# A change to a kernel

A Trainium2 kernel in raw Bass. Each change is traced through the code before it is run; then its result is given, and at the end why.

## The inputs

From the reference program:

~~~python
kernel_name = 'mk_prb_d1_jaxref_r4_5d60d1'
~~~

The reference program's inputs, by name, type and shape:

~~~text
L0_attn_x: float32 [2, 4096, 512]
L0_attn_W_to_kv: float32 [128, 512]
L0_attn_W_compress: float32 [64, 128]
L0_attn_ln_gamma: float32 [64]
L0_attn_ln_beta: float32 [64]
L0_attn_W_q_comp: float32 [64, 64]
L0_attn_W_kv_comp: float32 [128, 64]
L0_attn_W_comp2lat: float32 [128, 64]
L0_attn_W_out_res: float32 [512, 128]
L0_attn_b_out_res: float32 [512]
L0_ffn_router_w: float32 [16, 512]
L0_ffn_gate_w: float32 [16, 512, 256]
L0_ffn_up_w: float32 [16, 512, 256]
L0_ffn_down_w: float32 [16, 256, 512]
L0_ffn_shared_gate_w: float32 [512, 512]
L0_ffn_shared_up_w: float32 [512, 512]
L0_ffn_shared_down_w: float32 [512, 512]
~~~

## The kernel

This version passes the check below. Parts that the changes do not touch are left out, as marked.

~~~python
from contextlib import ExitStack
import math
import numpy as np
import concourse.bass as bass
from concourse import mybir
F32 = mybir.dt.float32
F32R = mybir.dt.float32r
BF16 = mybir.dt.bfloat16
I32 = mybir.dt.int32
ALU = mybir.AluOpType
ACT = mybir.ActivationFunctionType
AX = mybir.AxisListType
P = 128
B, T, D = 2, 4096, 512
N = B * T
E, FE, FS = 16, 256, 512
C = 64
LAT = 128
GT = 4
GROUP = GT * P
NG = N // GROUP
KD = D // P
FC = FS // P
RT = P
AHEAD = 4
NRT = 2 * N // RT + E
# ... lines 27 to 29 left out
LN_EPS = 1e-5
# ... lines 31 to 35 left out
CA = C + 1
def value(ap):
    return ap.bitcast(F32)
# ... lines 39 to 41 left out
        mm = pe.matmul(dst, w, m, start=(first and i == 0), stop=(last and i == len(terms) - 1))
    return mm
def after(eng, sem, value):
    if isinstance(value, int) and value <= 0:
        return
    eng.wait_ge(sem, value)
def hold(eng, gate):
    eng.sem_inc(gate, 1)
def build(nc, x, w_kv, w_compT, gamma, beta, w_qk, w_qk_swap, w_vT, w_c2l, w_outT, b_out, routerT,
# ... lines 51 to 59 left out
    with ExitStack() as ctx:
        keep = lambda name, shape, dt: ctx.enter_context(nc.sbuf_tensor(name, shape, dt))
        ident = keep("ident", [P, P], F32)
# ... lines 63 to 73 left out
def prepare(nc, x, w_kv, w_compT, gamma, beta, w_qk, w_qk_swap, w_vT, b_out, routerT, sh_gate, sh_up,
# ... lines 75 to 77 left out
    with ctx:
        sb = lambda name, shape, dt=F32: ctx.enter_context(nc.sbuf_tensor(name, shape, dt))
        ps = lambda name: ctx.enter_context(nc.psum_tensor(name, [P, 512], F32))
        sem = lambda name: ctx.enter_context(nc.semaphore(name))
# ... lines 82 to 93 left out
        x4 = [sb(f"x4_{i}", [P, GT, D]) for i in range(2)]
        xn4 = sb("xn4", [P, GT, D])
        xb4 = [sb(f"xb4_{i}", [P, GT, D]) for i in range(2)]
        xT = [[sb(f"xT_{i}{c}", [P, KD, GROUP], F32R) for c in "hl"] for i in range(2)]
        cs = [sb(f"cs_{i}", [P, 2, GROUP]) for i in range(2)]
# ... lines 99 to 119 left out
        HT = NRT // 2
        half = sb("half", [P, 2, E]); spot = sb("spot", [P, 4, 2]); spoti = sb("spoti", [P, 2], I32)
        listed = xn4[:, 0, :].bitcast(I32).rearrange("p (c a b) -> p c a b", a=P, b=2); listf = xn4[:, 1, 0:2 * P].rearrange("p (c a) -> p c a", a=P)
        tile_p = sb("tile_p", [P, 2])
        tb = [ps("tb0"), ps("tb1")]
        lb, nb = ps("lb"), ps("nb")
# ... lines 126 to 132 stand in the diff
        lT_ev, lback_done, wqk_ev, ch_hi = sem("lT_ev"), sem("lback_done"), sem("wqk_ev"), sem("ch_hi")
        cT_done, ch_done, pos_done, pos_ev = sem("cT_done"), sem("ch_done"), sem("pos_done"), sem("pos_ev")
        qkv_done, qk_done, v_done, slot_done = sem("qkv_done"), sem("qk_done"), sem("v_done"), sem("slot_done")
        f_done, sg_done, h_done = sem("f_done"), sem("sg_done"), sem("h_done")
        d_done, d_ev = sem("d_done"), sem("d_ev")
# ... lines 138 to 144 stand in the diff
        st_xn, hi_done, split_done, ht_done, hh_done = sem("st_xn"), sem("hi_done"), sem("split_done"), sem("ht_done"), sem("hh_done")
# ... lines 146 to 148 left out
        cleared, t_hi = sem("cleared"), sem("t_hi")
        loads = [(ident[:, :], ident_in), (ht[:, :], w_kv), (wcT[:, :], w_compT),
# ... lines 151 to 157 left out
        CONSTS = 16 * len(loads)
        staged = (x4[1][:, :, :], xb4[1][:, :, :], xb4[0][:, :, :])
        x_g = x.rearrange("(g j p) d -> g p j d", j=GT, p=P)
        base_g = base_d.rearrange("(g j p) d -> g p j d", j=GT, p=P)
        xn_g = xn_d.rearrange("(g j p) d -> g p j d", j=GT, p=P)
        rope_g = rope
        def pick_g(ap, n):
            return ap[n] if isinstance(n, int) else ap[bass.ds(n, 1)].rearrange("o p j d -> p (o j) d")
        def pick_e(ap, n):
            return ap[n] if isinstance(n, int) else ap[bass.ds(n, 1)].rearrange("o a b -> (o a) b")
        def run(eng, first, step):
            first()
# ... lines 170 to 178 stand in the diff
        def known(n, number):
            return isinstance(n, int) and n == number
        def times(n, q):
# ... lines 182 to 198 stand in the diff
                    sp.dma_start(dst, src.rearrange("(k p) f -> p k f", p=P)).then_inc(weights_in, 16)
                sp.wait_ge(setup, 1)
                for part in range(3):
# ... lines 202 to 207 stand in the diff
                ew_k = ew[:, 0:2 * 2 * FE].rearrange("p (k a f) -> p k a f", a=2, f=FE)
# ... lines 209 to 212 left out
            def store_ew(n, c):
                sp.wait_ge(ew_lo, 2 * n + c + 1)
                hold(sp, sp_gate)
                dst = ew_d[n] if isinstance(n, int) else ew_d[bass.ds(n, 1)].rearrange("o p a c f -> (o p) a c f")
                for a in range(2):
                    sp.dma_start(dst[:, a, c, :], value(ewp[a][:, :])).then_inc(ew_st, 16)
            def store_xn(n):
                sp.wait_ge(xn_done, n + 1)
                hold(sp, sp_gate)
# ... lines 222 to 237 stand in the diff
                    sp.dma_start(pick_g(base_g, s), xb4[1 - q][:, :, :]).then_inc(st_base[1 - q], 16)
            def store_qkv(n, q):
                sp.wait_ge(qk_done, n + 1)
                sp.wait_ge(v_done, n + 1)
                hold(sp, sp_gate)
                cols = slice(n * GROUP, (n + 1) * GROUP) if isinstance(n, int) else bass.ds(n * GROUP, GROUP)
                sp.dma_start(q_d[:, cols], qks[q][0:C, :]).then_inc(st_qkv[q], 16)
                sp.dma_start(k_d[:, cols], qks[q][C:2 * C, :]).then_inc(st_qkv[q], 16)
                vdst = v_d[n] if isinstance(n, int) else v_d[bass.ds(n, 1)].rearrange("o p c -> (o p) c")
                sp.dma_start(vdst, vs[q][:, :, :].rearrange("p j c -> p (j c)")).then_inc(st_qkv[q], 16)
            run(sp, first, step)
            for q in range(2):
                sp.wait_ge(st_qkv[q], 48 * NG // 2)
                sp.wait_ge(st_base[q], 16 * NG // 2)
# ... lines 252 to 254 left out
        def _(pe):
            def shared_gu(s, q, f):
# ... lines 257 to 261 left out
                if f == 0:
                    pe.wait_ge(t_ev, 4 * s + 4)
                    if known(s, 0):
                        pe.wait_ge(split_done, 3)
                g, u = gb[2 * (f % 2)], gb[2 * (f % 2) + 1]
                for dst, w in ((g, wgp), (u, wup)):
                    mm = parts(pe, dst[:, :], [([a[:, k, f * P:(f + 1) * P] for a in w], [a[:, k, :] for a in xT[q]])
                                               for k in range(KD)])
                mm.then_inc(f_done, 1)
            def shared_down(s, j, ks=(0, FC)):
                pe.wait_ge(h_done, 4 * s + ks[1])
                mm = parts(pe, gb[j][:, :], [([a[:, k, j * P:(j + 1) * P] for a in h], [a[:, k, :] for a in wdp])
# ... lines 274 to 287 stand in the diff
                if known(n, 0):
                    pe.wait_ge(wc_ev, 3)
                mm = parts(pe, lb[0:C + E, :], [([a[:, k, :] for a in wcrp], [a[:, k, :] for a in xT[q]]) for k in range(KD)])
                mm.then_inc(l_done, 1)
            def logits_back(n):
                pe.wait_ge(lT_ev, n + 1)
                after(pe, qk_done, n)
                for j in range(GT):
                    mm = pe.transpose(nb[:, j * (C + E):(j + 1) * (C + E)], lT[:, j * P:(j + 1) * P], ident[0:C + E, 0:C + E])
                mm.then_inc(lback_done, 1)
            def turn_c(n):
                pe.wait_ge(cn_done, n + 1)
                hold(pe, pe_gate)
                for j in range(GT):
                    mm = pe.transpose(nb[:, j * P:(j + 1) * P], cn[:, j, :, :].rearrange("p a c -> p (a c)"), ident[:, :])
                mm.then_inc(cT_done, 1)
            def positions(n):
# ... lines 305 to 309 left out
                for i in range(GT):
                    mm = pe.matmul(lb[:, GT * E:(GT + 1) * E], ones[:, :], mask[:, i, :], start=(i == 0), stop=(i == GT - 1))
                mm.then_inc(pos_done, 1)
            def qkv(n):
# ... lines 314 to 316 left out
                for i, dst in enumerate((nb, tb[0])):
                    pe.matmul(dst[:, :], wqkp[0][:, i, :], chs[:, :], start=True, stop=False)
                    mm = pe.matmul(dst[:, :], wqkp[1][:, i, :], chs[:, :], start=False, stop=True)
                mm.then_inc(qkv_done, 1)
            def turn_tiles():
                pe.wait_ge(idx_done, 1)
                for c in range(2):
                    mm = pe.transpose(lb[0:1, c * HT:(c + 1) * HT], spot[0:HT, 0, c:c + 1], ident[0:HT, 0:HT])
                mm.then_inc(te_done, 1)
            def turn_numbers():
                pe.wait_ge(lf_done, 1)
                for c in range(2):
                    pe.transpose(nb[:, c * HT:(c + 1) * HT], listf[0:HT, c, :], ident[0:HT, 0:HT])
                    mm = pe.transpose(nb[:, NRT + c * HT:NRT + (c + 1) * HT], listed[0:HT, c, :, 1].bitcast(F32), ident[0:HT, 0:HT])
                mm.then_inc(li_done, 1)
            def first():
                pe.wait_ge(consts, CONSTS)
# ... lines 334 to 354 stand in the diff
                    turn_numbers()
# ... lines 356 to 358 left out
                if s is not None:
                    shared_down(s, 0, (0, FC - 1))
# ... lines 361 to 371 stand in the diff
            def silu(s, f):
                t = 4 * s + f
                act.wait_ge(f_done, t + 1)
                after(act, ht_done, t - 1)
                act.activation(sg[f % 2][:, :], gb[2 * (f % 2)][:, :], ACT.Silu).then_inc(sg_done, 1)
            def hidden_high(s, f):
                act.wait_ge(ht_done, 4 * s + f + 1)
                if f == 0:
                    after(act, d_done, 4 * s)
                act.copy(h[0][:, f, :], ht[:, :]).then_inc(hh_done, 1)
            def expert_high(n, c):
                act.wait_ge(ew_in, 96 * n + 48 * c + 48)
# ... lines 384 to 390 stand in the diff
                act.copy(lT[:, :], lb[0:C + E, :]).then_inc(lT_ev, 1)
# ... lines 392 to 395 left out
            def weights_high():
# ... lines 397 to 447 stand in the diff
                for j in range(GT):
                    i = dve.tensor_scalar(xn4[:, j, :], x4[q][:, j, :], mvx[:, j, 0:1], rsx[:, j:j + 1],
                                          ALU.subtract, ALU.mult)
                i.then_inc(xn_done, 1)
# ... lines 452 to 462 stand in the diff
                i.then_inc(mvc_done, 1)
            def choose(n):
                rev = rt[:, 0:GT, :]
                lg = lc[:, :, C:C + E]
# ... lines 467 to 473 stand in the diff
                    linked(n, o + 2)
                    dve.tensor_tensor(pb[:, :, :], eq[:, :, :], rev, ALU.mult).then_inc(chain, 1)
                    linked(n, o + 3)
                    dve.tensor_reduce(pick[:, c, :], pb[:, :, :], AX.X, ALU.max).then_inc(chain, 1)
                    linked(n, o + 4)
                    dve.tensor_tensor(oh[:, c, :, :], rev, wide(pick[:, c, :]), ALU.is_equal).then_inc(chain, 1)
                    linked(n, o + 5)
# ... lines 481 to 487 stand in the diff
                after(dve, w_done, n - 1)
                dve.tensor_tensor(gap[q][:, :], top[:, 1, :], top[:, 0, :], ALU.subtract).then_inc(gap_done, 1)
            def normed(n):
                dve.wait_ge(rsc_done, n + 1)
                for j in range(GT):
                    i = dve.tensor_scalar(cn[:, j, :, :], lc[:, j, 0:C].unsqueeze(1).broadcast_to([P, 2, C]),
                                          mvc[:, j, 0:1], rsc[:, j:j + 1], ALU.subtract, ALU.mult)
                i.then_inc(cn_done, 1)
            def scaled(n):
# ... lines 497 to 518 stand in the diff
                dve.tensor_copy(slot[q][:, :, :], slotf[:, :, :]).then_inc(slot_done, 1)
# ... lines 520 to 525 stand in the diff
                dve.wait_ge(cn_done, n + 1)
                dve.tensor_copy(vs[q][:, :, 0:C - 1], cn[:, :, 0, 0:C - 1]).then_inc(v_done, 1)
                dve.wait_ge(rope_done, n + 1)
                dve.tensor_tensor(qks[q][:, :], t1[:, :], t2[:, :], ALU.add).then_inc(qk_done, 1)
            def hidden(s, f):
                t = 4 * s + f
                dve.wait_ge(sg_done, t + 1)
                after(dve, h_done, t)
                dve.tensor_tensor(ht[:, :], gb[2 * (f % 2) + 1][:, :], sg[f % 2][:, :], ALU.mult).then_inc(ht_done, 1)
# ... lines 535 to 548 stand in the diff
            def added(s, q, j):
                if j == 0:
                    dve.wait_ge(xb_done, s + 1)
                dve.wait_ge(d_done, 4 * s + j + 1)
                dve.tensor_tensor(xb4[q][:, j, :], gb[j][:, :], xb4[q][:, j, :], ALU.add).then_inc(d_ev, 1)
            def first():
                dve.memset(ones[:, :], 1.0)
                dve.memset(zeros, 0.0)
                for i, number in enumerate((-0.5, -1.0, math.e)):
# ... lines 558 to 563 stand in the diff
                dve.tensor_copy(carry[:, :], rt[:, GT, :])
                dve.wait_ge(wc_done, 1)
                dve.tensor_copy(wcr[:, :, 0:C], nb[:, 0:KD * C].rearrange("p (k c) -> p k c", k=KD)).then_inc(wc_ev, 1)
# ... lines 567 to 569 left out
                dve.tensor_tensor(wcrp[1][:, :, :], wcr[:, :, :], value(wcrp[0][:, :, :]), ALU.subtract).then_inc(wc_ev, 1)
                dve.wait_ge(wc_ev, 3)
# ... lines 572 to 577 stand in the diff
                    dve.tensor_tensor(low[:, :, :], src, value(high[:, :, :]), ALU.subtract).then_inc(split_done, 1)
                dve.wait_ge(split_done, 3)
            links = [NG * LINKS]
            def link(i):
                links[0] += 1
                i.then_inc(chain, 1)
                dve.wait_ge(chain, links[0])
            def count_tiles():
                dve.wait_ge(xb_done, NG)
# ... lines 587 to 598 left out
            def find_rows():
                slots = slots_all[:, :, :].rearrange("p t c -> p (t c)")
# ... lines 601 to 622 left out
            def table_of_tiles():
# ... lines 624 to 627 left out
                link(dve.tensor_scalar(cnt[:, 4, :], cnt[:, 3, :], 1.0, None, ALU.add))
# ... lines 629 to 631 left out
            def numbers_of_tiles():
                dve.wait_ge(li_done, 1)
# ... lines 634 to 666 stand in the diff
                    scaled(n)
                    state_low(n)
                if s is not None:
                    hidden_low(s, 3)
                if n is None:
# ... lines 672 to 707 stand in the diff
                after(pool, scattered[q], times(n, q) * 8)
                hold(pool, pool_gate)
                pool.tensor_tensor(odds[:, 0, :], powers[:, 2, :], gap[q][:, :], ALU.pow).then_inc(odds_chain, 1)
                pool.wait_ge(odds_chain, 3 * n + 1)
                hold(pool, pool_gate)
                pool.tensor_scalar(odds[:, 1, :], odds[:, 0, :], 1.0, None, ALU.add).then_inc(odds_chain, 1)
# ... lines 714 to 717 left out
            def first():
                pool.wait_ge(setup, 1)
                root(0, 0, mvx, rsx, mvx_done, rsx_done)
# ... lines 721 to 727 stand in the diff
                pool.wait_ge(cleared, 48)
                hold(pool, pool_gate)
                for j in range(GT):
# ... lines 731 to 743 stand in the diff
            pool.wait_ge(idx_done, 1)
# ... lines 745 to 749 left out
def routed(nc, ew_d, xn_d, rows_out, ident, table, upto_tiles, ids_all, w_tiles):
    with ExitStack() as ctx:
        sb = lambda name, shape, dt=F32: ctx.enter_context(nc.sbuf_tensor(name, shape, dt))
        ps = lambda name: ctx.enter_context(nc.psum_tensor(name, [P, 512], F32))
        sem = lambda name: ctx.enter_context(nc.semaphore(name))
# ... lines 755 to 763 left out
        tb, gu, hb, db = [[ps(f"e{n}{i}") for i in range(2)] for n in ("tb", "gu", "hb", "db")]
        w_in, w_ready = pair("w_in"), sem("w_ready")
        rows_in, stored = [sem(f"rows_in{i}") for i in range(AHEAD)], pair("rstored")
        t_done, t_hi, t_lo = sem("et_done"), sem("et_hi"), sem("et_lo")
# ... lines 768 to 770 left out
        sp_gate = sem("esp_gate")
# ... lines 772 to 774 left out
            def load(e, q, at):
                if at is not None:
                    done = sp.value_load(upto_tiles[0:1, at], min_val=1, max_val=NRT + 1)
                    sp.wait_ge(d_ev, done)
                    hold(sp, sp_gate)
                src = ew_d[e] if isinstance(e, int) else ew_d[bass.ds(e, 1)].rearrange("o p a c f -> (o p) a c f")
                for a in range(2):
                    for c in range(2):
                        sp.dma_start(value(w[:, 1 - q, a, c, :]), src[:, a, c, :]).then_inc(w_in[q], 16)
                sp.wait_ge(w_in[q], 32 * (e - q) + 64)
                sp.sem_inc(w_ready, 1)
# ... lines 786 to 799 left out
            def turn(t):
                pe.wait_ge(rows_in[t % AHEAD], 16 * (t // AHEAD) + 16)
                after(pe, t_lo, t - 1)
                for k in range(KD):
                    mm = pe.transpose(tb[t % 2][:, k * P:(k + 1) * P], rows[t % AHEAD][:, k * P:(k + 1) * P], ident[:, :])
                mm.then_inc(t_done, 1)
# ... lines 806 to 842 left out
            def turned(t):
                act.wait_ge(t_done, t + 1)
                after(act, gu_done, t - 1)
                act.copy(rT[t % 2][0][:, :, :], tb[t % 2][:, :].rearrange("p (k t) -> p k t", k=KD)).then_inc(t_hi, 1)
            def silu(t):
                act.wait_ge(gu_done, t + 1)
                after(act, h_done, t - 1)
                act.activation(sg[t % 2][:, :], gu[t % 2][:, 0:FE], ACT.Silu).then_inc(sg_done, 1)
# ... lines 851 to 880 left out
            def turned(t):
                dve.wait_ge(t_hi, t + 1)
                dve.tensor_tensor(rT[t % 2][1][:, :, :], tb[t % 2][:, :].rearrange("p (k t) -> p k t", k=KD),
                                  value(rT[t % 2][0][:, :, :]), ALU.subtract).then_inc(t_lo, 1)
            def hidden(t):
                dve.wait_ge(sg_done, t + 1)
                after(dve, hb_done, t - 1)
                dve.tensor_tensor(h[t % 2][:, :], gu[t % 2][:, FE:2 * FE], sg[t % 2][:, :], ALU.mult).then_inc(h_done, 1)
# ... lines 889 to 901 left out
            def gather(t):
                after(pool, t_done, t - AHEAD + 1)
                pool.indirect_dma_start(rows[t % AHEAD][:, :], None, xn_d[:, :],
                                        bass.IndirectOffsetOnAxis(ap=ids_all[:, t:t + 1], axis=0)).then_inc(rows_in[t % AHEAD], 16)
            for t in range(TILES):
                gather(t)
def attend(nc, w_kv, w_c2l, w_outT, tri_in, q_d, k_d, v_d, base_d, rows_out, out, ident, slots_all,
           w_vT, gamma, beta, fold_in):
    with ExitStack() as ctx:
        sb = lambda name, shape, dt=F32: ctx.enter_context(nc.sbuf_tensor(name, shape, dt))
        ps = lambda name: ctx.enter_context(nc.psum_tensor(name, [P, 512], F32))
        sem = lambda name: ctx.enter_context(nc.semaphore(name))
# ... lines 914 to 916 left out
        LAG, NB = 3, 4
# ... lines 918 to 939 left out
        sum_w, fold_ev, mo_done, mo_ev, chain = sem("sum_w"), sem("fold_ev"), sem("mo_done"), sem("mo_ev"), sem("a_chain")
        m_done, m_red, mc_done, mt_done, mrow = sem("m_done"), sem("m_red"), sem("mc_done"), sem("mt_done"), sem("mrow")
        s_done, e_done, sel_done, pv_done = sem("s_done"), sem("e_done"), sem("sel_done"), sem("pv_done")
# ... lines 943 to 949 stand in the diff
        units = [GT * (n % QB + 1) for n in range(NG)]
# ... lines 951 to 953 left out
        def low_there(eng, u):
            if u < 0:
                return
            if by_pool[u]:
                eng.wait_ge(pool_low, pool_before[u] + 1)
            else:
                eng.wait_ge(dve_low, u - pool_before[u] + 1)
        def make_low(eng, n, kb):
            u, d = first_unit[n] + kb, kb - GT * (n % QB)
            off = max(0, d) * P
            eng.wait_ge(e_done, u + 1)
            if d >= 0:
                eng.wait_ge(sel_done, GT * n + d + 1)
# ... lines 967 to 979 left out
        def _(sp):
            def load_base(n):
                after(sp, out_st[n % NB], 16 * (n // NB))
                sp.dma_start(base[n % NB][:, :, :], base_g[n]).then_inc(base_in[n % NB], 16)
            def store_out(n):
                sp.wait_ge(p_ev, GT * n + GT)
                sp.dma_start(out_g[n], base[n % NB][:, :, :]).then_inc(out_st[n % NB], 16)
# ... lines 987 to 998 left out
            for n in range(NB):
                load_base(n)
            for n in range(NG):
                if n + 2 < NG:
# ... lines 1003 to 1010 stand in the diff
        @block.tensor
        def _(pe):
            def max_scores(n, v):
# ... lines 1014 to 1020 left out
                mm = pe.matmul(mb[g % 2][:, 0:w], qh[n % 2][:, j * P:(j + 1) * P], khl[:, key:key + w],
                               start=True, stop=(c < m))
                if c == m:
                    mm = pe.matmul(mb[g % 2][:, w - P:w], identb[:, :], future[:, :], start=False, stop=True)
                mm.then_inc(m_done, 1)
            def turn_max(n):
                pe.wait_ge(mc_done, n + 1)
                after(pe, l_ev, n - 1)
                for j in range(GT):
                    mm = pe.matmul(nb[0:CA, j * P:(j + 1) * P], mcol[:, j, :], ident[:, :], start=True, stop=True)
# ... lines 1031 to 1135 left out
        def _(dve):
# ... lines 1137 to 1161 left out
            def output_low(n):
                dve.wait_ge(o_hi, n + 1)
                dve.tensor_tensor(oT[1][:, :], ob[:, :], value(oT[0][:, :]), ALU.subtract).then_inc(o_ev, 1)
            def combine(n, j):
                t = GT * n + j
                if j == 0:
# ... lines 1168 to 1174 stand in the diff
                                         op0=ALU.mult, op1=ALU.add).then_inc(p_ev, 1)
            dve.memset(mcol[:, :, :], 0.0)
            for q in range(2):
                dve.memset(value(qlm[q][C:P, :]), 0.0)
            dve.memset(value(kh1[C:P, :]), 0.0).then_inc(a_ready, 1)
            dve.wait_ge(a_ready, 1)
            dve.memset(value(kh1[C:CA, :]), 1.0)
            dve.tensor_copy(last[:, :], ident[:, C - 1:C + 1])
            dve.tensor_copy(identb[:, :], ident[:, :])
            lows_of(0)
            dve.wait_ge(const_in, CONSTS)
            dve.tensor_copy(future[:, :], tri[:, 1, :]).then_inc(a_ready, 1)
            dve.tensor_tensor(wz, wz, wo, ALU.add).then_inc(sum_w, 1)
# ... lines 1188 to 1196 left out
            dve.tensor_tensor(mop[1][:, :], mo2, value(mop[0][:, :]), ALU.subtract).then_inc(mo_ev, 1)
# ... lines 1198 to 1214 left out
        def _(pool):
            def gather(n, c):
# ... lines 1217 to 1230 stand in the diff
                for d in range(GT):
                    u = first_unit[n] + GT * (n % QB) + d
                    pool.wait_ge(e_done, u + 1)
                    for buf in (ex[u % NE], prp[u % NP][0]):
                        part = buf[:, d * P:(d + 1) * P]
# ... lines 1236 to 1243 stand in the diff
    angle = np.arange(T, dtype=f)[:, None] * inv[None, :]
# ... lines 1245 to 1263 left out
    return np.eye(P, dtype=f), tri, np.concatenate([rev, start], axis=1), upto, token, tile_p, fold
# ... lines 1265 to 1271 left out
    ident, tri, route, upto, token, tile_p, fold = shape_tables()
# ... lines 1273 to 1291 left out
~~~

## The check

Each version is built for the chip and then run in the instruction-level simulator with its race detector on. The run must end, and the outputs must be finite and agree with the reference within bounds. A version can fail by a data race, a semaphore race, a deadlock, NaN or inf, wrong values, a read of memory that it has not written, or a refusal by the build. The simulator fills memory that was never written with NaN and refuses most reads of bytes that still belong to an earlier tile. The race detector takes semaphore waits and drains, with what follows from them, as order. Queue order serves between TensorE's matmuls and transposes, except in the row-tile case below; on another engine it does not order a compute instruction's write after an earlier compute instruction's read, whatever the distance. It also counts as data races, when nothing orders them, two engines on one PSUM bank and 32-partition quadrant, reads included; two matmuls from different row tiles of one tiling mode into one bank and quadrant; and two Pool instructions in which different Q7 cores both read or both write the same 16 partitions, the cores being counted from each operand's start partition. A wait on an engine's compute instruction covers its earlier compute instructions. Most reads of SBUF or PSUM bytes last written under another tensor's name are refused, padding included.

## Change 1, to the kernel above

~~~diff
--- before.py
+++ after.py
@@ -126,7 +126,7 @@
         gb = [ps(f"gb{i}") for i in range(4)]
         consts, x_in = sem("consts"), [sem("x_in0"), sem("x_in1")]
         setup, wc_done, wc_ev = sem("setup"), sem("wc_done"), sem("wc_ev")
-        chain, pool_chain = sem("chain"), sem("pool_chain")
+        chain, root_chain = sem("chain"), [sem("root_chain0"), sem("root_chain1")]
         mvx_done, rsx_done, xn_done, xb_done = sem("mvx_done"), sem("rsx_done"), sem("xn_done"), sem("xb_done")
         mvc_done, rsc_done, cn_done = sem("mvc_done"), sem("rsc_done"), sem("cn_done")
         t_done, t_ev, l_done, mask_done = sem("t_done"), sem("t_ev"), sem("l_done"), sem("mask_done")
@@ -138,7 +138,7 @@
         scattered = [sem("scattered0"), sem("scattered1")]
         st_qkv = [sem("st_qkv0"), sem("st_qkv1")]
         st_base = [sem("st_base0"), sem("st_base1")]
-        rope_done = sem("rope_done")
+        rope_done, cs_in, x_chain = sem("rope_done"), [sem("cs_in0"), sem("cs_in1")], sem("x_chain")
         gap_done, odds_chain, w_done = sem("gap_done"), sem("odds_chain"), sem("w_done")
         sp_gate = sem("sp_gate")
         dve_gate, pe_gate, pool_gate = sem("dve_gate"), sem("pe_gate"), sem("pool_gate")
@@ -170,9 +170,11 @@
             step(None, 0, 0)
             step(0, 1, 1)
             step(1, 2, 0)
-            with eng.Fori(1, NG // 2 - 1) as i:
+            with eng.Fori(1, NG // 2 - 2) as i:
                 step(2 * i, 2 * i + 1, 1)
                 step(2 * i + 1, 2 * i + 2, 0)
+            step(NG - 4, NG - 3, 1)
+            step(NG - 3, NG - 2, 0)
             step(NG - 2, NG - 1, 1)
             step(NG - 1, None, 0)
         block = ctx.enter_context(nc.Block())
@@ -182,17 +184,19 @@
             return 8 * (n - q)
         @block.sync
         def _(sp):
-            def load(n, q):
+            def load_x(n, q):
                 if known(n, 1):
                     sp.wait_ge(split_done, 1)
                 after(sp, xn_done, n - 1)
                 after(sp, xb_done, n - 1)
+                hold(sp, sp_gate)
+                sp.dma_start(x4[q][:, :, :], pick_g(x_g, n)).then_inc(x_in[q], 16)
+            def load_cs(n, q):
                 after(sp, qk_done, n - 1)
                 hold(sp, sp_gate)
-                sp.dma_start(x4[q][:, :, :], pick_g(x_g, n)).then_inc(x_in[q], 16)
-                sp.dma_start(cs[q][:, :, :], pick_g(rope_g, n)).then_inc(x_in[q], 16)
+                sp.dma_start(cs[q][:, :, :], pick_g(rope_g, n)).then_inc(cs_in[q], 16)
             def first():
-                load(0, 0)
+                load_x(0, 0)
                 for dst, src in loads:
                     sp.dma_start(dst, src).then_inc(consts, 16)
                 for dst, src in zip(staged, (sh_gate, sh_up, sh_down)):
@@ -202,6 +206,8 @@
                     sp.dma_start(list_d.rearrange("(a p c) o -> a p (c o)", a=3, p=P)[part], zeros.bitcast(I32)).then_inc(cleared, 16)
                 store_xn(0)
                 load_ew(0, 0)
+                load_cs(0, 0)
+                load_x(1, 1)
             def load_ew(n, c):
                 after(sp, ew_lo, 2 * n + c)
                 hold(sp, sp_gate)
@@ -222,16 +228,19 @@
                 sp.dma_start(pick_g(xn_g, n), xn4[:, :, :]).then_inc(st_xn, 16)
             def step(s, n, q):
                 if n is not None:
-                    more = not (isinstance(n, int) and n == NG - 1)
+                    more = not known(n, NG - 1)
                     if more:
-                        load(n + 1, 1 - q)
+                        load_cs(n + 1, 1 - q)
                     store_ew(n, 0)
                     load_ew(n, 1)
-                    store_qkv(n, q)
+                    if more:
+                        store_xn(n + 1)
+                        if not known(n, NG - 2):
+                            load_x(n + 2, q)
                     store_ew(n, 1)
                     if more:
                         load_ew(n + 1, 0)
-                        store_xn(n + 1)
+                    store_qkv(n, q)
                 if s is not None:
                     sp.wait_ge(d_ev, 4 * s + 4)
                     hold(sp, sp_gate)
@@ -274,14 +283,16 @@
                                              for k in range(*ks)], first=(ks[0] == 0), last=(ks[1] == FC))
                 if ks[1] == FC:
                     mm.then_inc(d_done, 1)
-            def turn(n, q):
-                pe.wait_ge(xn_done, n + 1)
-                after(pe, qk_done, n)
-                for j in range(GT):
-                    after(pe, t_ev, 4 * n + j - 1)
-                    for k in range(KD):
-                        mm = pe.transpose(tb[j % 2][:, k * P:(k + 1) * P], xn4[:, j, k * P:(k + 1) * P], ident[:, :])
-                    mm.then_inc(t_done, 1)
+            def turn(n, j):
+                if j == 0:
+                    pe.wait_ge(xn_done, n + 1)
+                if j == 1:
+                    after(pe, rope_done, n)
+                if j > 1:
+                    pe.wait_ge(t_ev, 4 * n + j - 1)
+                for k in range(KD):
+                    mm = pe.transpose(tb[1 - j % 2][:, k * P:(k + 1) * P], xn4[:, j, k * P:(k + 1) * P], ident[:, :])
+                mm.then_inc(t_done, 1)
             def logits(n, q):
                 pe.wait_ge(t_ev, 4 * n + 4)
                 after(pe, pos_ev, n)
@@ -334,21 +345,21 @@
                 for k in range(KD):
                     mm = pe.matmul(nb[:, k * C:(k + 1) * C], ht[:, k * P:(k + 1) * P], wcT[:, :], start=True, stop=True)
                 mm.then_inc(wc_done, 1)
+                for j in range(GT):
+                    turn(0, j)
             def step(s, n, q):
                 if s is not None:
                     shared_gu(s, 1 - q, 0)
                 if n is not None:
-                    turn(n, q)
+                    logits(n, q)
                 if s is not None:
                     shared_gu(s, 1 - q, 1)
                 if n is not None:
-                    logits(n, q)
+                    logits_back(n)
                 if s is not None:
                     shared_gu(s, 1 - q, 2)
                 if n is None:
                     turn_tiles()
-                if n is not None:
-                    logits_back(n)
                 if s is not None:
                     shared_gu(s, 1 - q, 3)
                 if n is None:
@@ -361,11 +372,11 @@
                     shared_down(s, 1, (0, FC - 1))
                 if n is not None:
                     qkv(n)
-                if s is not None:
-                    shared_down(s, 0, (FC - 1, FC))
-                    shared_down(s, 1, (FC - 1, FC))
-                    shared_down(s, 2)
-                    shared_down(s, 3)
+                for j in range(GT):
+                    if s is not None:
+                        shared_down(s, j, (FC - 1, FC) if j < 2 else (0, FC))
+                    if n is not None and not known(n, NG - 1):
+                        turn(n + 1, j)
             run(pe, first, step)
         @block.scalar
         def _(act):
@@ -384,7 +395,8 @@
                 after(act, ew_st, 64 * n + 32 * c)
                 act.copy(ewp[0][:, :], ew[:, :]).then_inc(ew_hi, 1)
             def first():
-                pass
+                for j in range(GT):
+                    turned(0, 0, j)
             def logits_out(n):
                 act.wait_ge(l_done, n + 1)
                 after(act, lback_done, n)
@@ -397,51 +409,51 @@
                 act.wait_ge(weights_in, 48)
                 for (dst, _), src in zip((wgp, wup, wdp), staged):
                     act.copy(dst[:, :, :], src).then_inc(hi_done, 1)
+            def turned(n, q, j):
+                act.wait_ge(t_done, 4 * n + j + 1)
+                act.copy(xT[q][0][:, :, j * P:(j + 1) * P],
+                         tb[1 - j % 2][:, :].rearrange("p (k t) -> p k t", k=KD)).then_inc(t_hi, 1)
             def step(s, n, q):
                 if s is not None:
                     silu(s, 0)
-                if n is not None:
-                    for j in range(GT):
-                        act.wait_ge(t_done, 4 * n + j + 1)
-                        act.copy(xT[q][0][:, :, j * P:(j + 1) * P],
-                                 tb[j % 2][:, :].rearrange("p (k t) -> p k t", k=KD)).then_inc(t_hi, 1)
-                if s is not None:
                     hidden_high(s, 0)
-                if n is not None:
-                    if known(n, 0):
-                        weights_high()
-                    expert_high(n, 0)
-                if s is not None:
-                    silu(s, 1)
-                    hidden_high(s, 1)
+                if known(n, 0):
+                    weights_high()
                 if n is not None:
                     logits_out(n)
-                if s is not None:
-                    silu(s, 2)
-                    hidden_high(s, 2)
+                    expert_high(n, 0)
+                if s is not None:
+                    for f in range(1, FC - 1):
+                        silu(s, f)
+                        hidden_high(s, f)
+                if n is not None:
+                    expert_high(n, 1)
+                if s is not None:
                     silu(s, 3)
                 if n is not None:
                     state_high(n)
                 if s is not None:
                     hidden_high(s, 3)
-                if n is not None:
-                    expert_high(n, 1)
+                if n is not None and not known(n, NG - 1):
+                    for j in range(GT):
+                        turned(n + 1, 1 - q, j)
             run(act, first, step)
         @block.vector
         def _(dve):
-            LINKS = 18
+            LINKS = 17
             def linked(n, k):
                 dve.wait_ge(chain, n * LINKS + k)
-            def norm(n, q):
-                dve.wait_ge(x_in[q], times(n, q) * 2 + 32)
+            def norm_sums(n, q):
+                dve.wait_ge(x_in[q], times(n, q) + 16)
                 for j in range(GT):
                     i = dve.bn_stats(stx[:, j, :], x4[q][:, j, :])
-                i.then_inc(chain, 1)
-                linked(n, 1)
+                i.then_inc(x_chain, 1)
+                dve.wait_ge(x_chain, n + 1)
                 hold(dve, dve_gate)
                 for j in range(GT):
                     i = dve.bn_aggr(mvx[:, j, :], stx[:, j, :])
                 i.then_inc(mvx_done, 1)
+            def norm(n, q):
                 after(dve, st_xn, 16 * n)
                 after(dve, t_done, 4 * n)
                 dve.wait_ge(rsx_done, n + 1)
@@ -452,11 +464,11 @@
             def compressed(n):
                 dve.wait_ge(lback_done, n + 1)
                 dve.tensor_copy(lc[:, :, :], nb[:, 0:GT * (C + E)].rearrange("p (j c) -> p j c", j=GT)).then_inc(chain, 1)
-                linked(n, 2)
+                linked(n, 1)
                 for j in range(GT):
                     i = dve.bn_stats(stc[:, j, :], lc[:, j, 0:C])
                 i.then_inc(chain, 1)
-                linked(n, 3)
+                linked(n, 2)
                 hold(dve, dve_gate)
                 for j in range(GT):
                     i = dve.bn_aggr(mvc[:, j, :], stc[:, j, :])
@@ -467,7 +479,7 @@
                 wide = lambda ap: ap.unsqueeze(2).broadcast_to([P, GT, E])
                 for c in range(2):
                     src = lg if c == 0 else rest[:, :, :]
-                    o = 3 + 6 * c
+                    o = 2 + 6 * c
                     dve.tensor_reduce(top[:, c, :], src, AX.X, ALU.max).then_inc(chain, 1)
                     linked(n, o + 1)
                     dve.tensor_tensor(eq[:, :, :], src, wide(top[:, c, :]), ALU.is_equal).then_inc(chain, 1)
@@ -481,7 +493,7 @@
                     if c == 0:
                         dve.scalar_tensor_tensor(out=rest[:, :, :], in0=oh[:, 0, :, :], scalar=-BIG, in1=lg,
                                                  op0=ALU.mult, op1=ALU.add).then_inc(chain, 1)
-                        linked(n, 9)
+                        linked(n, 8)
             def mask_and_gap(n, q):
                 after(dve, pos_done, n)
                 dve.tensor_tensor(mask[:, :, :], oh[:, 0, :, :], oh[:, 1, :, :], ALU.add).then_inc(mask_done, 1)
@@ -497,22 +509,22 @@
                 dve.wait_ge(ch_hi, n + 1)
                 dve.tensor_scalar(chf[:, :], nb[:, :], gam[:, 0:1], bet[:, 0:1], ALU.mult, ALU.add).then_inc(chain, 1)
             def state_low(n):
-                linked(n, 15)
+                linked(n, 14)
                 dve.tensor_tensor(chs[C:P, :], chf[C:P, :], value(chs[C:P, :]), ALU.subtract).then_inc(ch_done, 1)
             def slots(n, q):
                 dve.wait_ge(pos_done, n + 1)
                 dve.tensor_tensor(pb[:, :, :], lb[:, 0:GT * E].rearrange("p (j e) -> p j e", e=E),
                                   carry[:, :].unsqueeze(1).broadcast_to([P, GT, E]), ALU.add).then_inc(chain, 1)
-                linked(n, 16)
+                linked(n, 15)
                 dve.tensor_tensor(carry[:, :], lb[:, GT * E:(GT + 1) * E], carry[:, :], ALU.add).then_inc(pos_ev, 1)
                 for c in range(2):
                     i = dve.tensor_tensor(pk[:, c, :, :], oh[:, c, :, :], pb[:, :, :], ALU.mult)
                 i.then_inc(chain, 1)
-                linked(n, 17)
+                linked(n, 16)
                 for c in range(2):
                     i = dve.tensor_reduce(slotf[:, :, c], pk[:, c, :, :], AX.X, ALU.add)
                 i.then_inc(chain, 1)
-                linked(n, 18)
+                linked(n, 17)
                 after(dve, scattered[q], times(n, q) * 8)
                 at = slice(n * GT, (n + 1) * GT) if isinstance(n, int) else bass.ds(n * GT, GT)
                 dve.tensor_copy(tok[q][:, :, :, 0], token[:, at].unsqueeze(2).broadcast_to([P, GT, 2]))
@@ -520,6 +532,7 @@
                 dve.tensor_copy(slots_all[:, at, :], slotf[:, :, :])
             def roped(n, q):
                 dve.wait_ge(qkv_done, n + 1)
+                dve.wait_ge(cs_in[q], times(n, q) + 16)
                 dve.tensor_tensor(t1[:, :], nb[:, :], cs[q][:, 0, :], ALU.mult)
                 dve.tensor_tensor(t2[:, :], tb[0][:, :], cs[q][:, 1, :], ALU.mult).then_inc(rope_done, 1)
                 after(dve, st_qkv[q], times(n, q) * 3)
@@ -535,14 +548,13 @@
             def hidden_low(s, f):
                 dve.wait_ge(hh_done, 4 * s + f + 1)
                 dve.tensor_tensor(h[1][:, f, :], ht[:, :], value(h[0][:, f, :]), ALU.subtract).then_inc(h_done, 1)
-            def turned_low(n, q):
-                if known(n, 1):
+            def turned_low(n, q, j):
+                if known(n, 1) and j == 0:
                     dve.wait_ge(cleared, 48)
-                for j in range(GT):
-                    dve.wait_ge(t_hi, 4 * n + j + 1)
-                    cols = slice(j * P, (j + 1) * P)
-                    dve.tensor_tensor(xT[q][1][:, :, cols], tb[j % 2][:, :].rearrange("p (k t) -> p k t", k=KD),
-                                      value(xT[q][0][:, :, cols]), ALU.subtract).then_inc(t_ev, 1)
+                dve.wait_ge(t_hi, 4 * n + j + 1)
+                cols = slice(j * P, (j + 1) * P)
+                dve.tensor_tensor(xT[q][1][:, :, cols], tb[1 - j % 2][:, :].rearrange("p (k t) -> p k t", k=KD),
+                                  value(xT[q][0][:, :, cols]), ALU.subtract).then_inc(t_ev, 1)
             def expert_low(n, c):
                 dve.wait_ge(ew_hi, 2 * n + c + 1)
                 dve.tensor_tensor(ewp[1][:, :], ew[:, :], value(ewp[0][:, :]), ALU.subtract).then_inc(ew_lo, 1)
@@ -558,6 +570,7 @@
                     dve.memset(powers[:, i, :], number)
                 dve.memset(vs[0][:, :, C - 1:C], 1.0)
                 dve.memset(vs[1][:, :, C - 1:C], 1.0).then_inc(setup, 1)
+                norm_sums(0, 0)
                 norm(0, 0)
                 dve.wait_ge(consts, CONSTS)
                 dve.tensor_copy(before[:, :], tri[:, 0, :])
@@ -572,6 +585,8 @@
                 dve.tensor_copy(wqkp[0][:, :, :], wqk[:, :, :]).then_inc(wqk_ev, 1)
                 dve.wait_ge(wqk_ev, 1)
                 dve.tensor_tensor(wqkp[1][:, :, :], wqk[:, :, :], value(wqkp[0][:, :, :]), ALU.subtract).then_inc(wqk_ev, 1)
+                for j in range(GT):
+                    turned_low(0, 0, j)
             def weights_low():
                 for i, ((high, low), src) in enumerate(zip((wgp, wup, wdp), staged)):
                     dve.wait_ge(hi_done, i + 1)
@@ -634,33 +649,38 @@
                 dve.tensor_copy(ids_all[:, :], nb[:, 0:NRT])
                 link(dve.tensor_copy(w_tiles[:, :], nb[:, NRT:2 * NRT]))
             def step(s, n, q):
+                more = n is not None and not known(n, NG - 1)
                 if s is not None:
                     hidden(s, 0)
-                if n is not None:
-                    turned_low(n, q)
-                if known(n, 0):
-                    weights_low()
-                if s is not None:
                     hidden_low(s, 0)
                 if n is None:
                     count_tiles()
                     find_spots()
-                if n is not None and not known(n, 0):
+                if known(n, 0):
+                    weights_low()
+                if more:
+                    norm_sums(n + 1, 1 - q)
+                if n is not None:
                     expert_low(n, 0)
+                if more:
+                    norm(n + 1, 1 - q)
                 if s is not None:
                     hidden(s, 1)
-                    hidden_low(s, 1)
-                    hidden(s, 2)
                 if n is not None:
                     compressed(n)
                 if s is not None:
+                    hidden_low(s, 1)
+                if n is not None:
+                    choose(n)
+                    mask_and_gap(n, q)
+                    normed(n)
+                if s is not None:
+                    hidden(s, 2)
                     hidden_low(s, 2)
                 if n is None:
                     table_of_tiles()
                 if n is not None:
-                    choose(n)
-                    mask_and_gap(n, q)
-                    normed(n)
+                    expert_low(n, 1)
                 if s is not None:
                     hidden(s, 3)
                 if n is not None:
@@ -672,36 +692,34 @@
                     numbers_of_tiles()
                     find_rows()
                 if n is not None:
-                    slots(n, q)
                     roped(n, q)
-                if s is not None:
-                    added(s, 1 - q, 0)
-                    added(s, 1 - q, 1)
-                if known(n, 0):
-                    expert_low(0, 0)
-                    norm(1, 1)
-                    expert_low(0, 1)
-                elif n is not None:
-                    expert_low(n, 1)
-                    if not known(n, NG - 1):
-                        norm(n + 1, 1 - q)
-                if s is not None:
-                    added(s, 1 - q, 2)
-                    added(s, 1 - q, 3)
+                for j in range(GT):
+                    if more:
+                        turned_low(n + 1, 1 - q, j)
+                    if s is not None:
+                        added(s, 1 - q, j)
+                    if j == 1 and n is not None:
+                        slots(n, q)
             run(dve, first, step)
         @block.gpsimd
         def _(pool):
             def root(n, per, mv, rs, waited, done):
                 pool.wait_ge(waited, n + 1)
                 hold(pool, pool_gate)
-                pool.tensor_scalar(rs[:, :], mv[:, :, 1], LN_EPS, None, ALU.add).then_inc(pool_chain, 1)
-                pool.wait_ge(pool_chain, 2 * n + 1 + per)
+                pool.tensor_scalar(rs[:, :], mv[:, :, 1], LN_EPS, None, ALU.add).then_inc(root_chain[per], 1)
+                pool.wait_ge(root_chain[per], n + 1)
                 pool.tensor_tensor(rs[:, :], rs[:, :], powers[:, 0, :], ALU.pow).then_inc(done, 1)
-            def biased(n, q):
-                after(pool, st_base[q], times(n, q))
-                for j in range(GT):
+            def biased(n, q, js):
+                if js[0] == 0:
+                    if known(n, 0):
+                        pool.wait_ge(consts, CONSTS)
+                        pool.wait_ge(split_done, 3)
+                    after(pool, st_base[q], times(n, q))
+                    hold(pool, pool_gate)
+                for j in range(*js):
                     i = pool.tensor_tensor(xb4[q][:, j, :], x4[q][:, j, :], bias[:, :], ALU.add)
-                i.then_inc(xb_done, 1)
+                if js[1] == GT:
+                    i.then_inc(xb_done, 1)
             def weighted(n, q):
                 first_w, second_w = (tok[q][:, :, c, 1].bitcast(F32) for c in range(2))
                 pool.wait_ge(gap_done, n + 1)
@@ -721,7 +739,11 @@
             def step(s, n, q):
                 if n is None:
                     return
+                if not known(n, NG - 1):
+                    root(n + 1, 0, mvx, rsx, mvx_done, rsx_done)
+                biased(n, q, (0, GT // 2))
                 root(n, 1, mvc, rsc, mvc_done, rsc_done)
+                biased(n, q, (GT // 2, GT))
                 weighted(n, q)
                 pool.wait_ge(slot_done, n + 1)
                 pool.wait_ge(w_done, n + 1)
@@ -731,13 +753,6 @@
                     for c in range(2):
                         pool.indirect_dma_start(list_d[:, :], bass.IndirectOffsetOnAxis(ap=slot[q][:, j, c:c + 1], axis=0),
                                                 tok[q][:, j, c, :], None).then_inc(scattered[q], 16)
-                if known(n, 0):
-                    pool.wait_ge(consts, CONSTS)
-                    pool.wait_ge(split_done, 3)
-                    biased(0, 0)
-                if not known(n, NG - 1):
-                    root(n + 1, 0, mvx, rsx, mvx_done, rsx_done)
-                    biased(n + 1, 1 - q)
             run(pool, first, step)
             for q in range(2):
                 pool.wait_ge(scattered[q], 128 * NG // 2)
@@ -943,7 +958,7 @@
         dve_low, pool_low, o_hi = sem("dve_low"), sem("pool_low"), sem("o_hi")
         o_ev, l_done, l_ev, p_done, p_ev = sem("o_ev"), sem("al_done"), sem("l_ev"), sem("p_done"), sem("p_ev")
         base_in, out_st = [[sem(f"{name}{i}") for i in range(NB)] for name in ("base_in", "out_st")]
-        one_in, two_in = sem("one_in"), sem("two_in")
+        one_in, two_in = [[sem(f"{name}{i}") for i in range(NB)] for name in ("one_in", "two_in")]
         base_g = base_d.rearrange("(g j p) d -> g p j d", j=GT, p=P)
         out_g = out.rearrange("b t d -> (b t) d").rearrange("(g j p) d -> g p j d", j=GT, p=P)
         CONSTS = 16 * 8
@@ -1003,8 +1018,8 @@
                     load_block(n + 2)
                 if n:
                     store_out(n - 1)
-                    if n - 1 + NB < NG:
-                        load_base(n - 1 + NB)
+                if 2 <= n < NG - NB + 2:
+                    load_base(n - 2 + NB)
             store_out(NG - 1)
             for b in range(NB):
                 sp.wait_ge(out_st[b], 16 * NG // NB)
@@ -1168,7 +1183,7 @@
                     dve.wait_ge(l_done, n + 1)
                     link(dve.reciprocal(lr[:, :], nb[:, 0:2 * GT]))
                     dve.sem_inc(l_ev, 1)
-                    dve.wait_ge(two_in, 16 * GT * (n + 1))
+                    dve.wait_ge(two_in[n % NB], 16 * GT * (n // NB + 1))
                 row = base[n % NB][:, j, :]
                 dve.wait_ge(p_done, t + 1)
                 dve.scalar_tensor_tensor(out=row, in0=pj[:, :], scalar=lr[:, 2 * j:2 * j + 1], in1=row,
@@ -1217,14 +1232,15 @@
                 if c == 0:
                     pool.wait_ge(base_in[n % NB], 16 * (n // NB) + 16)
                 else:
-                    pool.wait_ge(one_in, 16 * GT * (n + 1))
+                    pool.wait_ge(one_in[n % NB], 16 * GT * (n // NB + 1))
                 for j in range(GT):
                     pool.indirect_dma_start(base[n % NB][:, j, :], None, rows_out[:, :],
                                             bass.IndirectOffsetOnAxis(ap=slots_all[:, GT * n + j, c:c + 1], axis=0),
-                                            compute_op=ALU.add).then_inc((one_in, two_in)[c], 16)
+                                            compute_op=ALU.add).then_inc((one_in, two_in)[c][n % NB], 16)
             gather(0, 0)
             for n in range(NG):
-                gather(n, 1)
+                if n + 1 < NG:
+                    gather(n + 1, 0)
                 for kb in range(units[n]):
                     if by_pool[first_unit[n] + kb]:
                         make_low(pool, n, kb)
@@ -1236,8 +1252,10 @@
                         i = pool.affine_select(out=part, in_=part, pattern=[[1, P]], compare_op=ALU.is_ge, fill=0.0,
                                                base=0, channel_multiplier=-1)
                     i.then_inc(sel_done, 1)
+                if n == 0:
+                    gather(0, 1)
                 if n + 1 < NG:
-                    gather(n + 1, 0)
+                    gather(n + 1, 1)
 def rope_tables():
     f = np.float32
     inv = f(1.0) / np.power(f(10000.0), np.arange(0, C, 2, dtype=f) / f(C)).astype(f)
~~~

### Trace

1. Hunks in order.
- Semaphores: `pool_chain` becomes `root_chain[2]`; `cs_in[2]` and `x_chain` are new.
- `run`: the loop loses one trip, and two unrolled steps are added.
- SP: `load` splits into `load_x` and `load_cs`; `store_xn`, `store_qkv` and the loads move.
- PE: `turn(n, j)` moves to the end of the previous step, with banks `tb[1 - j % 2]`.
- ACT: `turned` is moved likewise and `expert_high` is reordered.
- DVE: `LINKS` 17, `norm_sums` split from `norm`, `turned_low` per j, `slots` after `roped`.
- Pool: `root(n+1,0)` and `biased(n)` in halves come first.
- Attend: `one_in`/`two_in` per slot, later `load_base`, earlier gathers.

2. Loop trips. NG = 8192/512 = 16. The old `Fori(1, 7)` followed by `step(14, 15, 1)` ends at n=14, so the end is exclusive. The new `Fori(1, 6)` covers i=1..5, n=3..12; then n=13, 14, 15 are integers. `known(n, NG - 2)` needs n=14 as an integer, and it is one. Each n occurs once with q = n mod 2.

3. Chain count. Per group: `compressed` 2 (links 1, 2); `choose` c=0 with o=2 makes 3..7, then `rest` makes 8; c=1 with o=8 makes 9..13; `chf` 14; `pb` 15, `pk` 16, `slotf` 17. The waits 14, 15, 16, 17 and `LINKS = 17` agree. The order on DVE is still `state_low` before `slots`.

4. x and cs semaphores. `times(n,q)` = 8(n-q). For n=0, 1 it is 0, so the wait is 16; for n=3 it is 16, so 32, and each slot gets one 16 per two groups. `x4[q]` is reloaded for n+2 after `xn_done` n+1 and `xb_done` n+1, which cover `norm(n)`, the earlier bn_stats, and `biased(n)`. `cs[1-q]` is reloaded after `qk_done` n, hence after `roped(n-1)`. `roped` gained `cs_in`. Only one load per semaphore can be in flight.

5. Does Pool read `x4` without waiting for `x_in`? `biased(n)` follows Pool's own wait in `root(n,0)` on `mvx_done` n+1, which DVE raises only after `x_in`. For n=0 that root is in `first`. Ordered.

6. mvx, rsx, stx. `norm_sums(n+1)` rewrites `stx` and `mvx`. `norm(n)` waited on `rsx_done` n+1, which follows both the bn_aggr and Pool's read of `mvx`. The reads of `mvx` by `norm(n)` itself are covered by `x_chain` n+2, since a wait covers DVE's earlier instructions. `root(n+1,0)` overwrites `rsx` after `mvx_done` n+2, again behind `norm(n)`. `root_chain[per]` counts n+1 per kind and the order of the two kinds no longer matters.

7. xn4. `norm(n+1)` waits for `st_xn` 16(n+1), the stores 0..n, and `t_done` 4(n+1), all of `turn(n)`. `store_xn(n+1)` waits for `xn_done` n+2. `turn(n+1, 0)` waits for the same value. Closed.

8. Banks tb0 and tb1, where `qkv` also writes tb[0].
- `turn(n+1,0)` writes tb[1], last read for j=2 of n; PE passed `t_ev` 4n+4 in `logits(n)`.
- `qkv(n)` writes tb[0], last read for j=3, behind the same wait.
- `turn(n+1,1)` writes tb[0] after `rope_done` n+1, which `roped(n)` raises on its tb[0] read.
- j=2 waits `t_ev` 4(n+1)+1, j=3 waits 4(n+1)+2.
ACT's reads lie behind `t_hi`, which DVE waits for before `t_ev`. The Trainium skill's rule of one engine per bank and quadrant is kept: `roped` reads tb[0] while PE writes only tb[1].

9. xT. `turned(n+1, 1-q, j)` overwrites the buffer read by `shared_gu(n-1)`. ACT has passed `silu(s,3)`, so `f_done` 4s+4. The DVE low half follows `t_hi`. For xT[1] the first time, `cleared` 48 is still waited at j=0, before the first low write.

10. lb and nb after moving `slots`. `logits(n+1)` waits `pos_ev` n+1, raised after both lb reads. `logits_back(n+1)` waits `qk_done` n+1. Next question: may `choose(n+1)` overwrite `oh` or `pb` still being read by `slots(n)`? The link waits 16 and 17, and link 1 of the next group, cover those reads and the last slot copies.

11. Start-up cycle? SP `first` ends in `load_x(1,1)` waiting `split_done` 1. That needs `weights_low`, hence `hi_done` from ACT and `weights_in`, whose DMAs SP issued earlier. ACT `first` needs `t_done` 1..4: PE `first` gets `xn_done` 1 from DVE, whose rsx comes from Pool `first`. PE j=2 waits `t_ev` 1, which DVE raises at the end of its `first`; nothing there waits on SP's blocked place. In step 0 DVE does `weights_low` before `norm_sums(1)`. Pool's `root(1,0)` then passes, and `biased(0)` has `split_done` 3 guarding xb4[0]; that also guards xb4[1] later.

12. Steady cycle, step n with s=n-1.
- DVE `expert_low(n,0)` needs ACT after `logits_out(n)`, which needs PE `logits` after `shared_gu(s,0)` only.
- `ew_in` for it came from SP step n-1.
- `norm(n+1)` needs Pool's first root, fed by `norm_sums` above it.
- `compressed` needs `logits_back`, after `shared_gu(s,1)`.
- `normed` needs `root(n,1)`, behind half of `biased`, which waits `st_base[q]` for group n-2. SP stores it at the end of its step n-1, after `store_qkv(n-1)`, all fed by DVE step n-1.
- `expert_low(n,1)` needs `load_ew(n,1)`, which SP issues before `store_xn` and `load_x`.
- In the tail, PE and DVE run j in the same order: down(j), turn(j) against turned_low(j), added(j). `roped` and `hidden_low(s,3)` come before it. PE `turn(n+1,2)` needs only turned_low 0.
No cycle appears.

13. n=15 issues no turn, `load_x`, `load_cs` or norm; `store_xn(15)` comes at n=14. `count_tiles` waits `xb_done` 16, raised in Pool step 15. The waits protecting `listed` in xn4 stand in omitted lines.

14. Attend semaphores. Slot n%4 gets 64 per use; waits of 64(n//4+1) match for both gathers and `combine`. Every `gather(n,1)` occurs: 0 and 1 at n=0, then n+1. The accumulates into one slot are separated by `base_in` and `one_in`.

15. Could the attend order lock? `load_base(n+2)` runs for n=2..13, that is 4..15, after `store_out(n-1)` and `out_st` of n-2. Pool at iteration n needs base n+1, loaded in SP iteration n-1 after `store_out(n-2)`. So `combine(n-2)` must not need Pool work of iteration n. With LAG 3 units and at least 4 units per group, group n-2 should finish within n-1, but the schedule of `combine` is omitted. `combine(n-2)` itself needs `two_in`, already issued at Pool iteration n-3. No printed line closes a cycle.

16. Weighing. No fault was found. The riskiest access is PE's early write of tb[0], closed by `after(pe, rope_done, n)`; the residual risk is the attend gather order of step 15. The forecast is a pass.

Verdict before the run: it passes the check (chance of passing: 79 in 100).

### Result

The version passed the check. It also gave the right result on a Trainium2 chip.

## Why change 1 passed

A near version failed with a semaphore race:

~~~text
SemaphoreRace: Pool (I-33782) waits for semaphore $228 one_in >= 64, which can be met by Pool (I-33745) (incremented it to 16), Pool (I-33748) (incremented it to 32), Pool (I-33751) (incremented it to 48), Pool (I-33754) (incremented it to 64) and also by Pool (I-33758) (incremented it to 80), Pool (I-33761) (incremented it to 96), Pool (I-33764) (incremented it to 112), Pool (I-33767) (incremented it to 128): on hardware the wait may pass after either.
~~~

From that version to this one:

~~~diff
--- before.py
+++ after.py
@@ -959,5 +959,5 @@
         o_ev, l_done, l_ev, p_done, p_ev = sem("o_ev"), sem("al_done"), sem("l_ev"), sem("p_done"), sem("p_ev")
         base_in, out_st = [[sem(f"{name}{i}") for i in range(NB)] for name in ("base_in", "out_st")]
-        one_in, two_in = sem("one_in"), sem("two_in")
+        one_in, two_in = [[sem(f"{name}{i}") for i in range(NB)] for name in ("one_in", "two_in")]
         base_g = base_d.rearrange("(g j p) d -> g p j d", j=GT, p=P)
         out_g = out.rearrange("b t d -> (b t) d").rearrange("(g j p) d -> g p j d", j=GT, p=P)
@@ -1184,5 +1184,5 @@
                     link(dve.reciprocal(lr[:, :], nb[:, 0:2 * GT]))
                     dve.sem_inc(l_ev, 1)
-                    dve.wait_ge(two_in, 16 * GT * (n + 1))
+                    dve.wait_ge(two_in[n % NB], 16 * GT * (n // NB + 1))
                 row = base[n % NB][:, j, :]
                 dve.wait_ge(p_done, t + 1)
@@ -1233,9 +1233,9 @@
                     pool.wait_ge(base_in[n % NB], 16 * (n // NB) + 16)
                 else:
-                    pool.wait_ge(one_in, 16 * GT * (n + 1))
+                    pool.wait_ge(one_in[n % NB], 16 * GT * (n // NB + 1))
                 for j in range(GT):
                     pool.indirect_dma_start(base[n % NB][:, j, :], None, rows_out[:, :],
                                             bass.IndirectOffsetOnAxis(ap=slots_all[:, GT * n + j, c:c + 1], axis=0),
-                                            compute_op=ALU.add).then_inc((one_in, two_in)[c], 16)
+                                            compute_op=ALU.add).then_inc((one_in, two_in)[c][n % NB], 16)
             gather(0, 0)
             for n in range(NG):
~~~

The riskiest spot is attend's reordered gathers. The new loop issues `gather(0, 0)` and `gather(1, 0)` before `gather(0, 1)` waits, so two sets of four accumulating DMAs (4 × 16 = 64 each) can be in flight together.

In the near version both sets raise one `one_in`. The message says that the wait `one_in >= 64`, meant for increments 16 to 64, can also be met by those to 128. `gather(0, 1)` could then accumulate into rows that `gather(0, 0)` has not finished.

The message says that the wait may pass after either set; the deciding rule is stated by the Trainium skill's DMA page: an in-flight DMA's early completions can fill another's count, so each in-flight slot needs its own semaphore. The line is `pool.wait_ge(one_in[n % NB], 16 * GT * (n // NB + 1))`: groups 0 and 1 use slots 0 and 1. A slot is reused by n + 4 only behind `base_in`, hence `out_st`, `p_ev` and the `two_in` wait.

Before the change, `gather(n, 1)` waited before `gather(n + 1, 0)` was issued, so one `one_in` sufficed. `two_in` gets the same split; no message names it, so its fault there is likely, not run. On the chip an early pass could lose an addition (not run); this version gave the right result.

The trace in hindsight. Step 14 decided it: the wait is 64(n//4 + 1), each slot gets 4 × 16 = 64 per use, and `base_in` and `one_in` separate accumulates into one slot. It did not state that `gather(0, 0)` and `gather(1, 0)` are in flight together, which is why one semaphore per slot is used here. Step 15 rested on the left-out placement of `combine` and guessed from `LAG` that no lock arises; the pass settles that no lock occurred in the run. Step 13 left the protection of `listed` to omitted lines; the pass settles that too for the simulator, and the chip run gave the right result. Step 8's early write of tb[0] closes as it said, by `rope_done`.

To carry over. When a change issues a later group's DMAs before the wait for an earlier group's, check whether both raise the same semaphore: unless the later group's increments are ordered after the earlier group's, a cumulative count that either can meet no longer tells which has landed, and giving each in-flight slot its own semaphore cures that.
